# A change to a kernel

A Trainium2 kernel in Tile for eight cores. Each change is traced through the code before it is run; then its result is given, and at the end why.

## The inputs

From the reference program:

~~~python
kernel_name = 'mk_flamingo_gated_d1_seqx_r8_c8734d'
~~~

The reference program's inputs, by name, type and shape, before any split over the cores:

~~~text
x: bfloat16 [16, 128, 256]
ctx_2048: bfloat16 [16, 128, 256]
g_xattn: bfloat16 [1]
g_ffn: bfloat16 [1]
L0_xattn_theta_w: bfloat16 [64, 128]
L0_xattn_theta_b: bfloat16 [64]
L0_xattn_phi_w: bfloat16 [64, 128]
L0_xattn_phi_b: bfloat16 [64]
L0_xattn_g_w: bfloat16 [64, 128]
L0_xattn_g_b: bfloat16 [64]
L0_xattn_ln_gamma: bfloat16 [64, 256]
L0_xattn_ln_beta: bfloat16 [64, 256]
L0_xattn_out_w: bfloat16 [128, 64]
L0_xattn_out_b: bfloat16 [128]
L0_ffn_w_gate: bfloat16 [1024, 256]
L0_ffn_w_up: bfloat16 [1024, 256]
L0_ffn_w_down: bfloat16 [256, 1024]
~~~

## The kernel

This version passes the check below.

~~~python
import concourse.tile as tile
from concourse import bass, mybir
from concourse.libnrt import PhysicalAddress, get_dma_mask_from_physical, logical_to_physical_core_id
from concourse.masks import make_identity
F32 = mybir.dt.float32
BF = mybir.dt.bfloat16
I16 = mybir.dt.int16
OP = mybir.AluOpType
ACT = mybir.ActivationFunctionType
AX = mybir.AxisListType
ET = mybir.EngineType
R = 8
ALL = [list(range(8))]
B2 = 2
EPS = 1e-5
def input_shard_spec():
    ax = ("core_a", "core_b", "hbm")
    return {
        "x": (ax, None, None),
        "ctx_2048": (ax, None, None),
        "L0_ffn_w_gate": (ax, None),
        "L0_ffn_w_up": (ax, None),
        "L0_ffn_w_down": (None, ax),
    }
def kernel(tc: tile.TileContext, ins: dict, outs: list) -> None:
    nc = tc.nc
    out = outs[0]
    V, S, G, T = nc.vector, nc.scalar, nc.gpsimd, nc.tensor
    col = lambda n: ins[n].rearrange("(p o) -> p o", o=1)
    with (
        tc.tile_pool(name="sb", bufs=1) as sb,
        tc.tile_pool(name="psA", bufs=2, space=bass.MemoryType.PSUM) as psA,
        tc.tile_pool(name="psB", bufs=2, space=bass.MemoryType.PSUM) as psB,
        tc.tile_pool(name="psG", bufs=4, space=bass.MemoryType.PSUM) as psG,
    ):
        def t_(shape, dt, name):
            return sb.tile(shape, dt, name=name)
        x_sb = t_([128, B2, 256], BF, "x_sb")
        ctx_sb = t_([128, B2, 256], BF, "ctx_sb")
        wtp = t_([128, 128], BF, "wtp")
        wgu = t_([128, 2, 256], BF, "wgu")
        wdn = t_([128, 2, 128], BF, "wdn")
        gw = t_([64, 128], BF, "gw")
        ow = t_([128, 64], BF, "ow")
        gam = t_([128, 256], BF, "gam")
        bet = t_([128, 256], BF, "bet")
        bias = t_([128, 4], BF, "bias")
        gs = t_([128, 2], BF, "gs")
        nc.sync.dma_start(x_sb[:], ins["x"].rearrange("b d t -> d b t"))
        nc.scalar.dma_start(ctx_sb[:], ins["ctx_2048"].rearrange("b d t -> d b t"))
        nc.sync.dma_start(wgu[:, 0, :], ins["L0_ffn_w_gate"][:, :])
        nc.scalar.dma_start(wgu[:, 1, :], ins["L0_ffn_w_up"][:, :])
        nc.sync.dma_start(wdn[:], ins["L0_ffn_w_down"].rearrange("(c p) i -> p c i", p=128))
        nc.sync.dma_start(ow[:], ins["L0_xattn_out_w"][:, :])
        G.dma_start(wtp[0:64, :], ins["L0_xattn_theta_w"][:, :])
        G.dma_start(wtp[64:128, :], ins["L0_xattn_phi_w"][:, :])
        ident = t_([128, 128], BF, "ident")
        make_identity(nc, ident[:])
        G.dma_start(gw[:], ins["L0_xattn_g_w"][:, :])
        G.dma_start(bias[0:64, 0:1], col("L0_xattn_theta_b"))
        G.dma_start(bias[0:64, 1:2], col("L0_xattn_phi_b"))
        G.dma_start(gs[:, 0:1], col("g_xattn").to_broadcast([128, 1]))
        G.dma_start(gs[:, 1:2], col("g_ffn").to_broadcast([128, 1]))
        for h in range(2):
            nc.sync.dma_start(bias[64 * h:64 * h + 64, 2:3], col("L0_xattn_g_b"))
        nc.sync.dma_start(bias[:, 3:4], col("L0_xattn_out_b"))
        for h in range(2):
            nc.sync.dma_start(gam[64 * h:64 * h + 64, :], ins["L0_xattn_ln_gamma"][:, :])
            nc.sync.dma_start(bet[64 * h:64 * h + 64, :], ins["L0_xattn_ln_beta"][:, :])
        S.preload_act_table_set("natural_log_exp_and_others")
        nident = t_([128, 128], BF, "nident")
        V.tensor_scalar(nident[:], ident[:], -1.0, None, OP.mult)
        ones = t_([128, 128], BF, "ones")
        V.memset(ones[:], 1.0)
        avg = t_([128, 128], F32, "avg")
        V.memset(avg[:], 0.0)
        V.memset(avg[0:64, 0:64], 1.0 / 64)
        V.memset(avg[64:128, 64:128], 1.0 / 64)
        epst = t_([128, 1], F32, "epst")
        V.memset(epst[:], EPS)
        k3 = {}
        for nm_, top in (("a", 1.875), ("w", 1.5)):
            k3[nm_] = t_([128, 3, 1], BF, "k3" + nm_)
            for i, v in enumerate((0.25, top, -top)):
                V.memset(k3[nm_][:, i, :], v)
        g_sb = t_([128, B2, 2, 65], BF, "g_sb")
        V.memset(g_sb[:, :, :, 64:65], 1.0)
        every = t_([128, B2, R, 256], BF, "every")
        G.memset(every[:], 0.0)
        def quant(u, nb, groups, cmul, kk, pre):
            uf = u.rearrange("p (g j n) -> p g j n", g=groups, j=32)
            shp = [128, groups, 32, nb]
            c = t_(shp, BF, pre + "c")
            t = t_(shp, BF, pre + "t")
            m = t_([128, groups, 16, nb], BF, pre + "m")
            lims = t_([128, 3, groups * nb], BF, pre + "lims")
            V.tensor_scalar(c[:].bitcast(I16), uf.bitcast(I16), 0x7F80, None, OP.bitwise_and)
            V.tensor_tensor(m[:], c[:, :, 0:16, :], c[:, :, 16:32, :], OP.max)
            k = 8
            while k >= 1:
                V.tensor_tensor(m[:, :, 0:k, :], m[:, :, 0:k, :], m[:, :, k:2 * k, :], OP.max)
                k //= 2
            if groups == 1:
                eb = m[:, 0, 0:1, :].to_broadcast([128, 3, nb])
                V.tensor_tensor(lims[:], eb, k3[kk][:].to_broadcast([128, 3, nb]), OP.mult)
            else:
                eb = m[:, :, 0, :].unsqueeze(1).to_broadcast([128, 3, groups, nb])
                V.tensor_tensor(lims[:].rearrange("p a (g n) -> p a g n", g=groups), eb,
                                k3[kk][:].unsqueeze(3).to_broadcast([128, 3, groups, nb]), OP.mult)
            lim = lambda i: lims[:, i, :].rearrange("p (g o n) -> p g o n", g=groups, o=1).to_broadcast(shp)
            V.tensor_tensor(c[:], c[:], lim(0), OP.max)
            V.tensor_tensor(t[:], uf, lim(1), OP.min)
            V.tensor_scalar(c[:], c[:], cmul, None, OP.mult)
            V.tensor_tensor(t[:], t[:], lim(2), OP.max)
            V.tensor_tensor(t[:], t[:], c[:], OP.add)
            return t[:].rearrange("p g j n -> p (g j n)"), c[:].rearrange("p g j n -> p (g j n)")
        def qtrans(ps, tf, cf, k, sl=None):
            d = slice(k * 128, (k + 1) * 128)
            T.matmul(ps[:, d], tf[:, d], ident[:], start=True, stop=False)
            T.matmul(ps[:, d], cf[:, d], nident[:], start=False, stop=True)
        st = t_([128, B2, 6], F32, "st")
        mv = t_([128, B2, 2], F32, "mv")
        rs = t_([128, B2], F32, "rs")
        for b in range(B2):
            V.bn_stats(st[:, b, :], x_sb[:, b, :])
        for b in range(B2):
            V.bn_aggr(mv[:, b, :], st[:, b, :])
        S.activation(rs[:], mv[:, :, 1], ACT.Ln, bias=epst[:])
        S.activation(rs[:], rs[:], ACT.Exp, scale=-0.5)
        xn = t_([128, B2, 256], BF, "xn")
        for b in range(B2):
            V.tensor_scalar(xn[:, b, :], x_sb[:, b, :], mv[:, b, 0:1], rs[:, b:b + 1], OP.subtract, OP.mult)
        aw = psA.tile([128, 512], BF, tag="A", name="aw")
        T.transpose(aw[:, 0:128], wtp[:], ident[:])
        T.transpose(aw[:, 128:192], gw[:], ident[0:64, 0:64])
        wA = t_([128, 192], BF, "wA")
        S.activation(wA[:, 0:128], aw[:, 0:128], ACT.Copy)
        S.activation(wA[:, 128:192], aw[:, 128:192], ACT.Copy)
        b3 = t_([128, 4], F32, "b3")
        V.tensor_copy(b3[0:64, 0:2], bias[0:64, 0:2])
        thp = psB.tile([64, 512], F32, tag="B", name="thp")
        T.matmul(thp[:], wA[:, 0:64], ctx_sb[:].rearrange("p b t -> p (b t)"), start=True, stop=True)
        theta = t_([64, B2, 256], BF, "theta")
        S.activation(theta[:].rearrange("p b t -> p (b t)"), thp[:], ACT.Identity, bias=b3[0:64, 0:1])
        php = psB.tile([64, B2, 256], F32, tag="B", name="php")
        phi = t_([64, B2, 256], BF, "phi")
        gp = psA.tile([128, B2, 2, 64], F32, tag="A", name="gp")
        for b in range(B2):
            T.matmul(php[:, b, :], wA[:, 64:128], xn[:, b, :], start=True, stop=True)
        S.activation(phi[:, 0, :], php[:, 0, :], ACT.Identity, bias=b3[0:64, 1:2])
        V.tensor_scalar(phi[:, 1, :], php[:, 1, :], b3[0:64, 1:2], None, OP.add)
        for b in range(B2):
            for k in range(2):
                T.matmul(gp[:, b, k, :], xn[:, b, k * 128:(k + 1) * 128], wA[:, 128:192], start=True, stop=True)
        S.activation(g_sb[:, :, :, 0:64], gp[:], ACT.Copy)
        nm = t_([128, B2, 2], F32, "nm")
        dg = t_([128, B2, 2, 128], BF, "dg")
        pT = t_([128, B2, 2, 256], BF, "pT")
        tx = psA.tile([128, B2, 2, 65], F32, tag="A", name="tx")
        scs, sTs = [], []
        for b in range(B2):
            sc = psG.tile([128, 2, 256], F32, tag="G", name="sc")
            for k in range(2):
                T.matmul(sc[:, k, :], theta[:, b, k * 128:(k + 1) * 128], phi[:, b, :], start=True, stop=True)
            scs.append(sc)
        for b in range(B2):
            V.tensor_reduce(nm[:, b, :], scs[b][:], AX.X, OP.max, negate=True)
            V.tensor_scalar(dg[:, b, 0, :], ident[:], nm[:, b, 0:1], None, OP.mult)
            S.activation(dg[:, b, 1, :], ident[:], ACT.Copy, scale=nm[:, b, 1:2])
            sT = psG.tile([128, 2, 256], F32, tag="G", name="sT")
            for k in range(2):
                T.matmul(sT[:, k, :], phi[:, b, k * 128:(k + 1) * 128], theta[:, b, :], start=True, stop=False)
                for m in range(2):
                    T.matmul(sT[:, k, m * 128:(m + 1) * 128], ones[:], dg[:, b, m, :], start=False, stop=(m == 1))
            S.activation(pT[:, b], sT[:], ACT.Exp)
            for m in range(2):
                for k in range(2):
                    T.matmul(tx[:, b, m, :], pT[:, b, k, m * 128:(m + 1) * 128], g_sb[:, b, k, :],
                             start=(k == 0), stop=(k == 1))
        rsum = t_([128, B2, 2, 1], F32, "rsum")
        txn = t_([128, 2, B2, 64], BF, "txn")
        V.tensor_copy(b3[:, 2:4], bias[:, 2:4])
        for b in range(B2):
            V.reciprocal(rsum[:, b], tx[:, b, :, 64:65])
            V.tensor_tensor(txn[:, :, b, :], tx[:, b, :, 0:64], rsum[:, b].to_broadcast([128, 2, 64]), OP.mult)
        txs = psB.tile([128, 256], F32, tag="B", name="txs")
        for m in range(2):
            T.matmul(txs[:, m * 128:(m + 1) * 128], txn[:, m].rearrange("p b l -> p (b l)"), ident[:],
                     start=True, stop=True)
        st2 = t_([128, 6], F32, "st2")
        V.bn_stats(st2[:], txs[:])
        mv2 = t_([128, 2], F32, "mv2")
        V.bn_aggr(mv2[:], st2[:])
        V.tensor_tensor(mv2[:, 0:1], mv2[:, 0:1], b3[:, 2:3], OP.add)
        V.scalar_tensor_tensor(mv2[:, 1:2], mv2[:, 0:1], mv2[:, 0:1], mv2[:, 1:2], OP.mult, OP.add)
        av = psA.tile([128, 2], F32, tag="A", name="av")
        T.matmul(av[:], avg[:], mv2[:], start=True, stop=True)
        avs = t_([128, 2], F32, "avs")
        V.tensor_copy(avs[:], av[:])
        mub = t_([128, 1], F32, "mub")
        nvr = t_([128, 1], F32, "nvr")
        V.scalar_tensor_tensor(nvr[:], avs[:, 0:1], avs[:, 0:1], avs[:, 1:2], OP.mult, OP.subtract)
        r2 = t_([128, 1], F32, "r2")
        S.activation(r2[:], nvr[:], ACT.Ln, bias=epst[:], scale=-1.0)
        S.activation(r2[:], r2[:], ACT.Exp, scale=-0.5)
        V.tensor_tensor(mub[:], avs[:, 0:1], b3[:, 2:3], OP.subtract)
        h1 = t_([128, 256], F32, "h1")
        V.scalar_tensor_tensor(h1[:], txs[:], mub[:], gam[:], OP.subtract, OP.mult)
        V.scalar_tensor_tensor(h1[:], h1[:], r2[:], bet[:], OP.mult, OP.add)
        h2 = t_([128, 256], BF, "h2")
        S.activation(h2[:], h1[:], ACT.Relu)
        th = t_([128, 2], F32, "th")
        S.activation(th[:], gs[:], ACT.Exp, scale=2.0)
        G.tensor_scalar(th[:], th[:], 1.0, None, OP.add)
        V.reciprocal(th[:], th[:])
        G.tensor_scalar(th[:], th[:], -2.0, 1.0, OP.mult, OP.add)
        xpc = t_([128, B2, 256], F32, "xpc")
        thb = t_([128, 1], F32, "thb")
        G.tensor_tensor(thb[:], th[:, 0:1], b3[:, 3:4], OP.mult)
        G.tensor_scalar(xpc[:], ctx_sb[:], th[:, 0:1], thb[:], OP.mult, OP.add)
        G.tensor_tensor(xpc[:], xpc[:], x_sb[:], OP.add)
        owp = psB.tile([128, 128], BF, tag="B", name="owp")
        for h in range(2):
            T.transpose(owp[64 * h:64 * h + 64, :], ow[:], ident[:])
        owT = t_([128, 128], BF, "owT")
        S.activation(owT[:], owp[:], ACT.Copy)
        wT = t_([128, 768], BF, "wT")
        wall = t_([128, R, 768], BF, "wall")
        wperm = t_([128, 768], BF, "wperm")
        G.tensor_copy(wperm[:, 0:512].rearrange("p (m j n) -> p m j n", m=2, j=32),
                      wgu[:].rearrange("p m (n j) -> p m j n", j=32))
        G.tensor_copy(wperm[:, 512:768].rearrange("p (m j n) -> p m j n", m=2, j=32),
                      wdn[:].rearrange("p m (n j) -> p m j n", j=32))
        tg_, cg_ = quant(wperm[:, 0:512], 8, 2, 96.0, "w", "wg")
        td_, cd_ = quant(wperm[:, 512:768], 4, 2, 96.0, "w", "wd")
        ps = psA.tile([128, 512], F32, tag="A", name="wps")
        for k in range(4):
            qtrans(ps, tg_, cg_, k)
        S.activation(wT[:, 0:512].rearrange("p (m j n) -> p m j n", m=4, j=32),
                     ps[:].rearrange("p (m n j) -> p m j n", m=4, j=32), ACT.Copy)
        ps = psA.tile([128, 512], F32, tag="A", name="wps2")
        for k in range(2):
            qtrans(ps, td_, cd_, k)
        S.activation(wT[:, 512:768], ps[:, 0:256], ACT.Copy)
        with tc.collective(replica_groups=ALL, shared_outs=[wall[:]], sems=1) as cc:
            (recv,) = cc.sems
            inc = cc.remote_dma_broadcast_einops(wall[:], wT[:], remote_sem=recv, repeat="R p f -> S p R f")
            cc.wait_inc(recv, inc, acquire=[wall[:]])
        fin = t_([128, B2, 256], BF, "fin")
        x1 = t_([128, B2, 256], F32, "x1")
        st3 = t_([128, B2, 6], F32, "st3")
        mv3 = t_([128, B2, 2], F32, "mv3")
        r3 = t_([128, B2], F32, "r3")
        for b in range(B2):
            wt = psA.tile([128, 256], F32, tag="A", name="wt")
            T.matmul(wt[:], owT[64 * b:64 * b + 64, :], h2[64 * b:64 * b + 64, :], start=True, stop=True)
            V.scalar_tensor_tensor(x1[:, b, :], wt[:], th[:, 0:1], xpc[:, b, :], OP.mult, OP.add)
            V.bn_stats(st3[:, b, :], x1[:, b, :])
            V.bn_aggr(mv3[:, b, :], st3[:, b, :])
            S.activation(r3[:, b:b + 1], mv3[:, b, 1:2], ACT.Ln, bias=epst[:])
            S.activation(r3[:, b:b + 1], r3[:, b:b + 1], ACT.Exp, scale=-0.5)
        xqTs = []
        for b in range(B2):
            n = f"b{b}"
            xq = t_([128, 256], BF, n + "xq")
            V.tensor_scalar(xq[:].rearrange("p (j n) -> p j n", j=32), x1[:, b, :].rearrange("p (n j) -> p j n", j=32),
                            mv3[:, b, 0:1], r3[:, b:b + 1], OP.subtract, OP.mult)
            tf, cf = quant(xq[:], 8, 1, 24.0, "a", n + "q")
            qT = psA.tile([128, 256], F32, tag="A", name="qT")
            for k in range(2):
                qtrans(qT, tf, cf, k)
            xqT = t_([128, 256], BF, n + "xqT")
            S.activation(xqT[:], qT[:], ACT.Copy)
            xqTs.append(xqT)
        for b in range(B2):
            n = f"b{b}"
            xqT = xqTs[b]
            u_ = t_([128, 1024], BF, n + "u")
            for hh in range(2):
                gg = psG.tile([128, 512], F32, tag="G", name="gg")
                uu = psG.tile([128, 512], F32, tag="G", name="uu")
                for (dst, off) in ((gg, 0), (uu, 256)):
                    for k in range(2):
                        T.matmul(dst[:], xqT[:, k * 128:(k + 1) * 128],
                                 wall[:, hh * 4:(hh + 1) * 4, off + k * 128:off + (k + 1) * 128],
                                 start=(k == 0), stop=(k == 1))
                sl_ = t_([128, 512], BF, n + f"sl{hh}")
                S.activation(sl_[:], gg[:], ACT.Silu)
                V.tensor_tensor(u_[:, hh * 512:(hh + 1) * 512], sl_[:], uu[:], OP.mult)
            halves = [(0, 8)] if b == 0 else [(0, 4), (4, 8)]
            dn = psB.tile([128, 256], F32, tag="B", name="dn")
            for (lo, hi) in halves:
                ti, ci = quant(u_[:, lo * 128:hi * 128], 4, hi - lo, 24.0, "a", n + f"i{lo}")
                for q in range(lo, hi, 4):
                    iT = psA.tile([128, 512], F32, tag="A", name="iT")
                    for k in range(4):
                        kk = q - lo + k
                        d = slice(k * 128, (k + 1) * 128)
                        s_ = slice(kk * 128, (kk + 1) * 128)
                        T.matmul(iT[:, d], ti[:, s_], ident[:], start=True, stop=False)
                        T.matmul(iT[:, d], ci[:, s_], nident[:], start=False, stop=True)
                    iTs = t_([128, 512], BF, n + f"iTs{q}")
                    S.activation(iTs[:], iT[:], ACT.Copy)
                    for k in range(4):
                        T.matmul(dn[:], iTs[:, k * 128:(k + 1) * 128], wall[:, q + k, 512:768],
                                 start=(q + k == 0), stop=(q + k == 7))
            V.scalar_tensor_tensor(fin[:, b, :], dn[:], th[:, 1:2], x1[:, b, :], OP.mult, OP.add)
            with tc.collective(replica_groups=ALL, shared_outs=[every[:]], sems=1, alternate_barrier_sems=True) as cc:
                (recv,) = cc.sems
                for arm in tc.SwitchCoreId([ET.Pool], n=128):
                    rank = arm.logical % R
                    phys = lambda r: logical_to_physical_core_id(arm.logical - rank + r, arm.node_id_4)
                    masks = [get_dma_mask_from_physical(phys(r), phys(0)) for r in range(R)]
                    if rank == 0:
                        cc.wait_entry_barrier(synchronizes=[every[:]])
                        cc.wait_inc(recv, sum(bin(m).count('1') for m in masks[1:]), acquire=[every[:]])
                        continue
                    pa0 = PhysicalAddress.from_phys(
                        phys(0), node_id=arm.node_id_4)
                    cc.remote_dma(every[:, b, rank, :], fin[:, b, :], remote_sem=recv, pid=pa0.pnc,
                                  routing_id=pa0.rid, dma_engine_mask=masks[rank])
            nc.sync.dma_start(out[b:b + 1, :, :].rearrange("n o t -> o n t"), fin[:, b:b + 1, :])
            nc.sync.dma_start(out[b + 2:16:2, :, :].rearrange("n o t -> o n t"), every[:, b, 1:R, :])
~~~

## The check

Each version is built for the chip and then run in the instruction-level simulator with its race detector on. The run must end, and the outputs must be finite and agree with the reference within bounds. A version can fail by a data race, a semaphore race, a deadlock, NaN or inf, wrong values, a read of memory that it has not written, or a refusal by the build. The simulator fills memory that was never written with NaN and refuses most reads of bytes that still belong to an earlier tile. Tile gives a tile its slot at its first write; tiles of one tag take their slots in the order in which the code first writes them, while other ready work may be reordered; a deadlock over slots is found when the kernel is built. The race detector takes semaphore waits and drains, with what follows from them, as order. Queue order serves between TensorE's matmuls and transposes, except in the row-tile case below; on another engine it does not order a compute instruction's write after an earlier compute instruction's read, whatever the distance. It also counts as data races, when nothing orders them, two engines on one PSUM bank and 32-partition quadrant, reads included; two matmuls from different row tiles of one tiling mode into one bank and quadrant; and two Pool instructions in which different Q7 cores both read or both write the same 16 partitions, the cores being counted from each operand's start partition. A wait on an engine's compute instruction covers its earlier compute instructions. Most reads of SBUF or PSUM bytes last written under another tensor's name are refused, padding included.

## Change 1, to the kernel above

~~~diff
--- before.py
+++ after.py
@@ -26,11 +26,12 @@
     nc = tc.nc
     out = outs[0]
     V, S, G, T = nc.vector, nc.scalar, nc.gpsimd, nc.tensor
-    col = lambda n: ins[n].rearrange("(p o) -> p o", o=1)
+    row = lambda n: ins[n].rearrange("(o p) -> o p", o=1)
     with (
         tc.tile_pool(name="sb", bufs=1) as sb,
         tc.tile_pool(name="psA", bufs=2, space=bass.MemoryType.PSUM) as psA,
-        tc.tile_pool(name="psB", bufs=2, space=bass.MemoryType.PSUM) as psB,
+        tc.tile_pool(name="psB", bufs=1, space=bass.MemoryType.PSUM) as psB,
+        tc.tile_pool(name="psX", bufs=1, space=bass.MemoryType.PSUM) as psX,
         tc.tile_pool(name="psG", bufs=4, space=bass.MemoryType.PSUM) as psG,
     ):
         def t_(shape, dt, name):
@@ -44,38 +45,33 @@
         ow = t_([128, 64], BF, "ow")
         gam = t_([128, 256], BF, "gam")
         bet = t_([128, 256], BF, "bet")
-        bias = t_([128, 4], BF, "bias")
+        brow = t_([1, 320], BF, "brow")
         gs = t_([128, 2], BF, "gs")
-        nc.sync.dma_start(x_sb[:], ins["x"].rearrange("b d t -> d b t"))
-        nc.scalar.dma_start(ctx_sb[:], ins["ctx_2048"].rearrange("b d t -> d b t"))
-        nc.sync.dma_start(wgu[:, 0, :], ins["L0_ffn_w_gate"][:, :])
-        nc.scalar.dma_start(wgu[:, 1, :], ins["L0_ffn_w_up"][:, :])
-        nc.sync.dma_start(wdn[:], ins["L0_ffn_w_down"].rearrange("(c p) i -> p c i", p=128))
-        nc.sync.dma_start(ow[:], ins["L0_xattn_out_w"][:, :])
-        G.dma_start(wtp[0:64, :], ins["L0_xattn_theta_w"][:, :])
-        G.dma_start(wtp[64:128, :], ins["L0_xattn_phi_w"][:, :])
         ident = t_([128, 128], BF, "ident")
         make_identity(nc, ident[:])
+        nc.sync.dma_start(x_sb[:], ins["x"].rearrange("b d t -> d b t"))
+        nc.sync.dma_start(wtp[0:64, :], ins["L0_xattn_theta_w"][:, :])
+        nc.sync.dma_start(wtp[64:128, :], ins["L0_xattn_phi_w"][:, :])
+        nc.sync.dma_start(ctx_sb[:], ins["ctx_2048"].rearrange("b d t -> d b t"))
+        nc.sync.dma_start(wgu[:, 0, :], ins["L0_ffn_w_gate"][:, :])
+        nc.sync.dma_start(wgu[:, 1, :], ins["L0_ffn_w_up"][:, :])
+        nc.sync.dma_start(wdn[:], ins["L0_ffn_w_down"].rearrange("(c p) i -> p c i", p=128))
+        G.dma_start(brow[:, 0:64], row("L0_xattn_theta_b"))
+        G.dma_start(brow[:, 64:128], row("L0_xattn_phi_b"))
         G.dma_start(gw[:], ins["L0_xattn_g_w"][:, :])
-        G.dma_start(bias[0:64, 0:1], col("L0_xattn_theta_b"))
-        G.dma_start(bias[0:64, 1:2], col("L0_xattn_phi_b"))
-        G.dma_start(gs[:, 0:1], col("g_xattn").to_broadcast([128, 1]))
-        G.dma_start(gs[:, 1:2], col("g_ffn").to_broadcast([128, 1]))
-        for h in range(2):
-            nc.sync.dma_start(bias[64 * h:64 * h + 64, 2:3], col("L0_xattn_g_b"))
-        nc.sync.dma_start(bias[:, 3:4], col("L0_xattn_out_b"))
+        G.dma_start(brow[:, 128:192], row("L0_xattn_g_b"))
+        G.dma_start(gs[:, 0:1], ins["g_xattn"].rearrange("(p o) -> p o", o=1).to_broadcast([128, 1]))
+        G.dma_start(gs[:, 1:2], ins["g_ffn"].rearrange("(p o) -> p o", o=1).to_broadcast([128, 1]))
+        nc.sync.dma_start(ow[:], ins["L0_xattn_out_w"][:, :])
+        nc.sync.dma_start(brow[:, 192:320], row("L0_xattn_out_b"))
         for h in range(2):
             nc.sync.dma_start(gam[64 * h:64 * h + 64, :], ins["L0_xattn_ln_gamma"][:, :])
             nc.sync.dma_start(bet[64 * h:64 * h + 64, :], ins["L0_xattn_ln_beta"][:, :])
         S.preload_act_table_set("natural_log_exp_and_others")
-        nident = t_([128, 128], BF, "nident")
-        V.tensor_scalar(nident[:], ident[:], -1.0, None, OP.mult)
-        ones = t_([128, 128], BF, "ones")
+        ones = t_([128, 512], BF, "ones")
         V.memset(ones[:], 1.0)
-        avg = t_([128, 128], F32, "avg")
-        V.memset(avg[:], 0.0)
-        V.memset(avg[0:64, 0:64], 1.0 / 64)
-        V.memset(avg[64:128, 64:128], 1.0 / 64)
+        avg = t_([128, 64], F32, "avg")
+        V.memset(avg[:], 1.0 / 128)
         epst = t_([128, 1], F32, "epst")
         V.memset(epst[:], EPS)
         k3 = {}
@@ -85,9 +81,12 @@
                 V.memset(k3[nm_][:, i, :], v)
         g_sb = t_([128, B2, 2, 65], BF, "g_sb")
         V.memset(g_sb[:, :, :, 64:65], 1.0)
+        nident, i24, ni24 = (t_([128, 128], BF, n) for n in ("nident", "i24", "ni24"))
+        V.tensor_scalar(nident[:], ident[:], -1.0, None, OP.mult)
+        V.tensor_scalar(i24[:], ident[:], 24.0, None, OP.mult)
+        V.tensor_scalar(ni24[:], ident[:], -24.0, None, OP.mult)
         every = t_([128, B2, R, 256], BF, "every")
-        G.memset(every[:], 0.0)
-        def quant(u, nb, groups, cmul, kk, pre):
+        def limits(u, nb, groups, kk, pre):
             uf = u.rearrange("p (g j n) -> p g j n", g=groups, j=32)
             shp = [128, groups, 32, nb]
             c = t_(shp, BF, pre + "c")
@@ -110,14 +109,20 @@
             lim = lambda i: lims[:, i, :].rearrange("p (g o n) -> p g o n", g=groups, o=1).to_broadcast(shp)
             V.tensor_tensor(c[:], c[:], lim(0), OP.max)
             V.tensor_tensor(t[:], uf, lim(1), OP.min)
+            V.tensor_tensor(t[:], t[:], lim(2), OP.max)
+            return t, c
+        flat = lambda a: a[:].rearrange("p g j n -> p (g j n)")
+        def quant(u, nb, groups, cmul, kk, pre):
+            t, c = limits(u, nb, groups, kk, pre)
             V.tensor_scalar(c[:], c[:], cmul, None, OP.mult)
-            V.tensor_tensor(t[:], t[:], lim(2), OP.max)
             V.tensor_tensor(t[:], t[:], c[:], OP.add)
-            return t[:].rearrange("p g j n -> p (g j n)"), c[:].rearrange("p g j n -> p (g j n)")
-        def qtrans(ps, tf, cf, k, sl=None):
+            return flat(t), flat(c)
+        def qtrans(ps, tf, cf, k, j=None):
+            j = k if j is None else j
             d = slice(k * 128, (k + 1) * 128)
-            T.matmul(ps[:, d], tf[:, d], ident[:], start=True, stop=False)
-            T.matmul(ps[:, d], cf[:, d], nident[:], start=False, stop=True)
+            e = slice(j * 128, (j + 1) * 128)
+            T.matmul(ps[:, d], tf[:, e], ident[:], start=True, stop=False)
+            T.matmul(ps[:, d], cf[:, e], nident[:], start=False, stop=True)
         st = t_([128, B2, 6], F32, "st")
         mv = t_([128, B2, 2], F32, "mv")
         rs = t_([128, B2], F32, "rs")
@@ -136,33 +141,37 @@
         wA = t_([128, 192], BF, "wA")
         S.activation(wA[:, 0:128], aw[:, 0:128], ACT.Copy)
         S.activation(wA[:, 128:192], aw[:, 128:192], ACT.Copy)
-        b3 = t_([128, 4], F32, "b3")
-        V.tensor_copy(b3[0:64, 0:2], bias[0:64, 0:2])
-        thp = psB.tile([64, 512], F32, tag="B", name="thp")
-        T.matmul(thp[:], wA[:, 0:64], ctx_sb[:].rearrange("p b t -> p (b t)"), start=True, stop=True)
+        thp = psG.tile([64, 512], F32, tag="G", name="thp")
+        T.matmul(thp[:], wA[:, 0:64], ctx_sb[:].rearrange("p b t -> p (b t)"), start=True, stop=False)
+        T.matmul(thp[:], brow[:, 0:64], ones[0:1, :], start=False, stop=True)
         theta = t_([64, B2, 256], BF, "theta")
-        S.activation(theta[:].rearrange("p b t -> p (b t)"), thp[:], ACT.Identity, bias=b3[0:64, 0:1])
-        php = psB.tile([64, B2, 256], F32, tag="B", name="php")
+        S.activation(theta[:].rearrange("p b t -> p (b t)"), thp[:], ACT.Copy)
+        php = psG.tile([64, B2, 256], F32, tag="G", name="php")
         phi = t_([64, B2, 256], BF, "phi")
         gp = psA.tile([128, B2, 2, 64], F32, tag="A", name="gp")
         for b in range(B2):
-            T.matmul(php[:, b, :], wA[:, 64:128], xn[:, b, :], start=True, stop=True)
-        S.activation(phi[:, 0, :], php[:, 0, :], ACT.Identity, bias=b3[0:64, 1:2])
-        V.tensor_scalar(phi[:, 1, :], php[:, 1, :], b3[0:64, 1:2], None, OP.add)
+            T.matmul(php[:, b, :], wA[:, 64:128], xn[:, b, :], start=True, stop=False)
+            T.matmul(php[:, b, :], brow[:, 64:128], ones[0:1, 0:256], start=False, stop=True)
+        S.activation(phi[:, 0, :], php[:, 0, :], ACT.Copy)
+        V.tensor_copy(phi[:, 1, :], php[:, 1, :])
         for b in range(B2):
             for k in range(2):
-                T.matmul(gp[:, b, k, :], xn[:, b, k * 128:(k + 1) * 128], wA[:, 128:192], start=True, stop=True)
+                T.matmul(gp[:, b, k, :], xn[:, b, k * 128:(k + 1) * 128], wA[:, 128:192], start=True, stop=False)
+                T.matmul(gp[:, b, k, :], ones[0:1, 0:128], brow[:, 128:192], start=False, stop=True)
         S.activation(g_sb[:, :, :, 0:64], gp[:], ACT.Copy)
         nm = t_([128, B2, 2], F32, "nm")
         dg = t_([128, B2, 2, 128], BF, "dg")
         pT = t_([128, B2, 2, 256], BF, "pT")
         tx = psA.tile([128, B2, 2, 65], F32, tag="A", name="tx")
-        scs, sTs = [], []
+        scs = []
         for b in range(B2):
             sc = psG.tile([128, 2, 256], F32, tag="G", name="sc")
             for k in range(2):
                 T.matmul(sc[:, k, :], theta[:, b, k * 128:(k + 1) * 128], phi[:, b, :], start=True, stop=True)
             scs.append(sc)
+        rsum = t_([128, B2, 2, 1], F32, "rsum")
+        txn = t_([128, B2, 2, 64], BF, "txn")
+        st2 = t_([128, B2, 6], F32, "st2")
         for b in range(B2):
             V.tensor_reduce(nm[:, b, :], scs[b][:], AX.X, OP.max, negate=True)
             V.tensor_scalar(dg[:, b, 0, :], ident[:], nm[:, b, 0:1], None, OP.mult)
@@ -171,66 +180,73 @@
             for k in range(2):
                 T.matmul(sT[:, k, :], phi[:, b, k * 128:(k + 1) * 128], theta[:, b, :], start=True, stop=False)
                 for m in range(2):
-                    T.matmul(sT[:, k, m * 128:(m + 1) * 128], ones[:], dg[:, b, m, :], start=False, stop=(m == 1))
+                    T.matmul(sT[:, k, m * 128:(m + 1) * 128], ones[:, 0:128], dg[:, b, m, :],
+                             start=False, stop=(m == 1))
             S.activation(pT[:, b], sT[:], ACT.Exp)
             for m in range(2):
                 for k in range(2):
                     T.matmul(tx[:, b, m, :], pT[:, b, k, m * 128:(m + 1) * 128], g_sb[:, b, k, :],
                              start=(k == 0), stop=(k == 1))
-        rsum = t_([128, B2, 2, 1], F32, "rsum")
-        txn = t_([128, 2, B2, 64], BF, "txn")
-        V.tensor_copy(b3[:, 2:4], bias[:, 2:4])
+        txs = psA.tile([128, 256], F32, tag="A", name="txs")
+        mv2 = t_([128, B2, 2], F32, "mv2")
+        av = psB.tile([128, 2], F32, tag="B", name="av")
         for b in range(B2):
             V.reciprocal(rsum[:, b], tx[:, b, :, 64:65])
-            V.tensor_tensor(txn[:, :, b, :], tx[:, b, :, 0:64], rsum[:, b].to_broadcast([128, 2, 64]), OP.mult)
-        txs = psB.tile([128, 256], F32, tag="B", name="txs")
-        for m in range(2):
-            T.matmul(txs[:, m * 128:(m + 1) * 128], txn[:, m].rearrange("p b l -> p (b l)"), ident[:],
-                     start=True, stop=True)
-        st2 = t_([128, 6], F32, "st2")
-        V.bn_stats(st2[:], txs[:])
-        mv2 = t_([128, 2], F32, "mv2")
-        V.bn_aggr(mv2[:], st2[:])
-        V.tensor_tensor(mv2[:, 0:1], mv2[:, 0:1], b3[:, 2:3], OP.add)
-        V.scalar_tensor_tensor(mv2[:, 1:2], mv2[:, 0:1], mv2[:, 0:1], mv2[:, 1:2], OP.mult, OP.add)
-        av = psA.tile([128, 2], F32, tag="A", name="av")
-        T.matmul(av[:], avg[:], mv2[:], start=True, stop=True)
+            V.tensor_tensor(txn[:, b], tx[:, b, :, 0:64], rsum[:, b].to_broadcast([128, 2, 64]), OP.mult)
+            V.bn_stats(st2[:, b, :], txn[:, b].rearrange("p m l -> p (m l)"))
+            V.bn_aggr(mv2[:, b, :], st2[:, b, :])
+            V.scalar_tensor_tensor(mv2[:, b, 1:2], mv2[:, b, 0:1], mv2[:, b, 0:1], mv2[:, b, 1:2], OP.mult, OP.add)
+            for m in range(2):
+                T.matmul(txs[64 * b:64 * b + 64, m * 128:(m + 1) * 128], txn[:, b, m, :], ident[:],
+                         start=True, stop=True)
+            T.matmul(av[64 * b:64 * b + 64, :], avg[:], mv2[:, b, :], start=True, stop=True)
         avs = t_([128, 2], F32, "avs")
         V.tensor_copy(avs[:], av[:])
-        mub = t_([128, 1], F32, "mub")
         nvr = t_([128, 1], F32, "nvr")
         V.scalar_tensor_tensor(nvr[:], avs[:, 0:1], avs[:, 0:1], avs[:, 1:2], OP.mult, OP.subtract)
         r2 = t_([128, 1], F32, "r2")
         S.activation(r2[:], nvr[:], ACT.Ln, bias=epst[:], scale=-1.0)
         S.activation(r2[:], r2[:], ACT.Exp, scale=-0.5)
-        V.tensor_tensor(mub[:], avs[:, 0:1], b3[:, 2:3], OP.subtract)
         h1 = t_([128, 256], F32, "h1")
-        V.scalar_tensor_tensor(h1[:], txs[:], mub[:], gam[:], OP.subtract, OP.mult)
-        V.scalar_tensor_tensor(h1[:], h1[:], r2[:], bet[:], OP.mult, OP.add)
         h2 = t_([128, 256], BF, "h2")
-        S.activation(h2[:], h1[:], ACT.Relu)
+        V.scalar_tensor_tensor(h1[:], txs[:], avs[:, 0:1], gam[:], OP.subtract, OP.mult)
+        V.scalar_tensor_tensor(h2[:], h1[:], r2[:], bet[:], OP.mult, OP.add)
+        V.tensor_scalar(h2[:], h2[:], 0.0, None, OP.max)
         th = t_([128, 2], F32, "th")
         S.activation(th[:], gs[:], ACT.Exp, scale=2.0)
         G.tensor_scalar(th[:], th[:], 1.0, None, OP.add)
         V.reciprocal(th[:], th[:])
         G.tensor_scalar(th[:], th[:], -2.0, 1.0, OP.mult, OP.add)
-        xpc = t_([128, B2, 256], F32, "xpc")
-        thb = t_([128, 1], F32, "thb")
-        G.tensor_tensor(thb[:], th[:, 0:1], b3[:, 3:4], OP.mult)
-        G.tensor_scalar(xpc[:], ctx_sb[:], th[:, 0:1], thb[:], OP.mult, OP.add)
-        G.tensor_tensor(xpc[:], xpc[:], x_sb[:], OP.add)
+        thh = t_([128, 1], BF, "thh")
+        thl = t_([128, 1], F32, "thl")
+        thI = t_([128, 2, 128], BF, "thI")
+        tob = t_([1, 128], BF, "tob")
+        owT = t_([128, 128], BF, "owT")
+        G.tensor_copy(thh[:], th[:, 0:1])
+        G.tensor_tensor(thl[:], th[:, 0:1], thh[:], OP.subtract)
+        G.tensor_scalar(thI[:, 0, :], ident[:], th[:, 0:1], None, OP.mult)
+        G.tensor_scalar(thI[:, 1, :], ident[:], thl[:], None, OP.mult)
+        G.tensor_scalar(tob[:], brow[:, 192:320], th[0:1, 0:1], None, OP.mult)
         owp = psB.tile([128, 128], BF, tag="B", name="owp")
         for h in range(2):
             T.transpose(owp[64 * h:64 * h + 64, :], ow[:], ident[:])
-        owT = t_([128, 128], BF, "owT")
-        S.activation(owT[:], owp[:], ACT.Copy)
+        S.activation(owT[:], owp[:], ACT.Copy, scale=th[:, 0:1])
+        x1 = psX.tile([128, B2, 256], F32, tag="X", name="x1")
+        for b in range(B2):
+            T.matmul(x1[:, b, :], ident[:], x_sb[:, b, :], start=True, stop=False)
+            for i in range(2):
+                T.matmul(x1[:, b, :], thI[:, i, :], ctx_sb[:, b, :], start=False, stop=False)
+            T.matmul(x1[:, b, :], tob[:], ones[0:1, 0:256], start=False, stop=False)
+            T.matmul(x1[:, b, :], owT[64 * b:64 * b + 64, :], h2[64 * b:64 * b + 64, :], start=False, stop=True)
         wT = t_([128, 768], BF, "wT")
-        wall = t_([128, R, 768], BF, "wall")
+        wall = t_([128, R, 512], BF, "wall")
+        walld = t_([128, R, 256], BF, "walld")
         wperm = t_([128, 768], BF, "wperm")
         G.tensor_copy(wperm[:, 0:512].rearrange("p (m j n) -> p m j n", m=2, j=32),
                       wgu[:].rearrange("p m (n j) -> p m j n", j=32))
         G.tensor_copy(wperm[:, 512:768].rearrange("p (m j n) -> p m j n", m=2, j=32),
                       wdn[:].rearrange("p m (n j) -> p m j n", j=32))
+        G.memset(every[:].rearrange("p b r t -> p (b r t)").bitcast(F32), 0.0)
         tg_, cg_ = quant(wperm[:, 0:512], 8, 2, 96.0, "w", "wg")
         td_, cd_ = quant(wperm[:, 512:768], 4, 2, 96.0, "w", "wd")
         ps = psA.tile([128, 512], F32, tag="A", name="wps")
@@ -238,27 +254,28 @@
             qtrans(ps, tg_, cg_, k)
         S.activation(wT[:, 0:512].rearrange("p (m j n) -> p m j n", m=4, j=32),
                      ps[:].rearrange("p (m n j) -> p m j n", m=4, j=32), ACT.Copy)
-        ps = psA.tile([128, 512], F32, tag="A", name="wps2")
+        ps = psB.tile([128, 512], F32, tag="B", name="wps2")
         for k in range(2):
             qtrans(ps, td_, cd_, k)
         S.activation(wT[:, 512:768], ps[:, 0:256], ACT.Copy)
-        with tc.collective(replica_groups=ALL, shared_outs=[wall[:]], sems=1) as cc:
-            (recv,) = cc.sems
-            inc = cc.remote_dma_broadcast_einops(wall[:], wT[:], remote_sem=recv, repeat="R p f -> S p R f")
-            cc.wait_inc(recv, inc, acquire=[wall[:]])
+        cctx = tc.collective(replica_groups=ALL, shared_outs=[wall[:], walld[:], every[:]], sems=4)
+        cc = cctx.__enter__()
+        sg, sd, sf0, sf1 = cc.sems
+        ig = cc.remote_dma_broadcast_einops(wall[:], wT[:, 0:512], remote_sem=sg, repeat="R p f -> S p R f")
+        id_ = cc.remote_dma_broadcast_einops(walld[:], wT[:, 512:768], remote_sem=sd, repeat="R p f -> S p R f")
+        cc.wait_inc(sg, ig, acquire=[wall[:]])
+        cc.wait_inc(sd, id_, acquire=[walld[:]])
         fin = t_([128, B2, 256], BF, "fin")
-        x1 = t_([128, B2, 256], F32, "x1")
         st3 = t_([128, B2, 6], F32, "st3")
         mv3 = t_([128, B2, 2], F32, "mv3")
         r3 = t_([128, B2], F32, "r3")
         for b in range(B2):
-            wt = psA.tile([128, 256], F32, tag="A", name="wt")
-            T.matmul(wt[:], owT[64 * b:64 * b + 64, :], h2[64 * b:64 * b + 64, :], start=True, stop=True)
-            V.scalar_tensor_tensor(x1[:, b, :], wt[:], th[:, 0:1], xpc[:, b, :], OP.mult, OP.add)
             V.bn_stats(st3[:, b, :], x1[:, b, :])
             V.bn_aggr(mv3[:, b, :], st3[:, b, :])
             S.activation(r3[:, b:b + 1], mv3[:, b, 1:2], ACT.Ln, bias=epst[:])
             S.activation(r3[:, b:b + 1], r3[:, b:b + 1], ACT.Exp, scale=-0.5)
+        junk = t_([128, 1], F32, "junk")
+        S.activation(junk[:], r3[:, 1:2], ACT.Silu)
         xqTs = []
         for b in range(B2):
             n = f"b{b}"
@@ -272,11 +289,11 @@
             xqT = t_([128, 256], BF, n + "xqT")
             S.activation(xqT[:], qT[:], ACT.Copy)
             xqTs.append(xqT)
-        for b in range(B2):
-            n = f"b{b}"
+        dn = psB.tile([128, B2, 256], F32, tag="B", name="dn")
+        for b in range(B2):
             xqT = xqTs[b]
-            u_ = t_([128, 1024], BF, n + "u")
             for hh in range(2):
+                n = f"b{b}h{hh}"
                 gg = psG.tile([128, 512], F32, tag="G", name="gg")
                 uu = psG.tile([128, 512], F32, tag="G", name="uu")
                 for (dst, off) in ((gg, 0), (uu, 256)):
@@ -284,40 +301,43 @@
                         T.matmul(dst[:], xqT[:, k * 128:(k + 1) * 128],
                                  wall[:, hh * 4:(hh + 1) * 4, off + k * 128:off + (k + 1) * 128],
                                  start=(k == 0), stop=(k == 1))
-                sl_ = t_([128, 512], BF, n + f"sl{hh}")
+                sl_ = t_([128, 512], BF, n + "sl")
+                up_ = t_([128, 512], BF, n + "up")
+                u_ = t_([128, 512], BF, n + "u")
                 S.activation(sl_[:], gg[:], ACT.Silu)
-                V.tensor_tensor(u_[:, hh * 512:(hh + 1) * 512], sl_[:], uu[:], OP.mult)
-            halves = [(0, 8)] if b == 0 else [(0, 4), (4, 8)]
-            dn = psB.tile([128, 256], F32, tag="B", name="dn")
-            for (lo, hi) in halves:
-                ti, ci = quant(u_[:, lo * 128:hi * 128], 4, hi - lo, 24.0, "a", n + f"i{lo}")
-                for q in range(lo, hi, 4):
-                    iT = psA.tile([128, 512], F32, tag="A", name="iT")
-                    for k in range(4):
-                        kk = q - lo + k
-                        d = slice(k * 128, (k + 1) * 128)
-                        s_ = slice(kk * 128, (kk + 1) * 128)
-                        T.matmul(iT[:, d], ti[:, s_], ident[:], start=True, stop=False)
-                        T.matmul(iT[:, d], ci[:, s_], nident[:], start=False, stop=True)
-                    iTs = t_([128, 512], BF, n + f"iTs{q}")
-                    S.activation(iTs[:], iT[:], ACT.Copy)
-                    for k in range(4):
-                        T.matmul(dn[:], iTs[:, k * 128:(k + 1) * 128], wall[:, q + k, 512:768],
-                                 start=(q + k == 0), stop=(q + k == 7))
-            V.scalar_tensor_tensor(fin[:, b, :], dn[:], th[:, 1:2], x1[:, b, :], OP.mult, OP.add)
-            with tc.collective(replica_groups=ALL, shared_outs=[every[:]], sems=1, alternate_barrier_sems=True) as cc:
-                (recv,) = cc.sems
-                for arm in tc.SwitchCoreId([ET.Pool], n=128):
-                    rank = arm.logical % R
-                    phys = lambda r: logical_to_physical_core_id(arm.logical - rank + r, arm.node_id_4)
-                    masks = [get_dma_mask_from_physical(phys(r), phys(0)) for r in range(R)]
-                    if rank == 0:
-                        cc.wait_entry_barrier(synchronizes=[every[:]])
-                        cc.wait_inc(recv, sum(bin(m).count('1') for m in masks[1:]), acquire=[every[:]])
-                        continue
-                    pa0 = PhysicalAddress.from_phys(
-                        phys(0), node_id=arm.node_id_4)
-                    cc.remote_dma(every[:, b, rank, :], fin[:, b, :], remote_sem=recv, pid=pa0.pnc,
-                                  routing_id=pa0.rid, dma_engine_mask=masks[rank])
+                S.activation(up_[:], uu[:], ACT.Copy)
+                V.tensor_tensor(u_[:], sl_[:], up_[:], OP.mult)
+                t, c = limits(u_[:], 4, 4, "a", n + "i")
+                tf, cf = flat(t), flat(c)
+                cT = psA.tile([128, 512], F32, tag="A", name="cT")
+                tT = psA.tile([128, 512], F32, tag="A", name="tT")
+                cs, ts = t_([128, 512], BF, n + "cs"), t_([128, 512], BF, n + "ts")
+                ks = [slice(k * 128, (k + 1) * 128) for k in range(4)]
+                for d in ks:
+                    T.matmul(cT[:, d], cf[:, d], ni24[:], start=True, stop=True)
+                for d in ks:
+                    T.matmul(tT[:, d], cf[:, d], i24[:], start=True, stop=False)
+                    T.matmul(tT[:, d], tf[:, d], ident[:], start=False, stop=True)
+                S.activation(cs[:], cT[:], ACT.Copy)
+                S.activation(ts[:], tT[:], ACT.Copy)
+                for i, src in enumerate((cs, ts)):
+                    for k, d in enumerate(ks):
+                        T.matmul(dn[:, b, :], src[:, d], walld[:, hh * 4 + k, :],
+                                 start=(hh == 0 and i == 0 and k == 0), stop=(hh == 1 and i == 1 and k == 3))
+            d1 = t_([128, 256], F32, f"d1{b}")
+            S.activation(d1[:], dn[:, b, :], ACT.Copy, scale=th[:, 1:2])
+            V.tensor_tensor(fin[:, b, :], d1[:], x1[:, b, :], OP.add)
+            recv = (sf0, sf1)[b]
+            for arm in tc.SwitchCoreId([ET.Pool], n=128):
+                rank = arm.logical % R
+                phys = lambda r: logical_to_physical_core_id(arm.logical - rank + r, arm.node_id_4)
+                masks = [get_dma_mask_from_physical(phys(r), phys(0)) for r in range(R)]
+                if rank == 0:
+                    cc.wait_inc(recv, sum(bin(m).count("1") for m in masks[1:]), acquire=[every[:]])
+                    continue
+                pa0 = PhysicalAddress.from_phys(phys(0), node_id=arm.node_id_4)
+                cc.remote_dma(every[:, b, rank, :], fin[:, b, :], remote_sem=recv, pid=pa0.pnc,
+                              routing_id=pa0.rid, dma_engine_mask=masks[rank])
             nc.sync.dma_start(out[b:b + 1, :, :].rearrange("n o t -> o n t"), fin[:, b:b + 1, :])
             nc.sync.dma_start(out[b + 2:16:2, :, :].rearrange("n o t -> o n t"), every[:, b, 1:R, :])
+        cctx.__exit__(None, None, None)
~~~

### Trace

1. Hunks in order.
- `col` becomes `row`. psB drops to 1 buffer and psX (1 buffer) is added.
- `bias` is replaced by `brow` [1,320]. Loads change queue. `avg` becomes [128,64] of 1/128, `ones` becomes [128,512], and `i24`, `ni24` are new. The memset of `every` moves.
- `quant` is split into `limits` and `quant`; `qtrans` gains `j`.
- Biases enter `thp`, `php` and `gp` by K=1 matmuls. `thp` and `php` move to tag G.
- The norm statistics are taken from `txn`; `txs` moves to tag A and `av` to tag B.
- `x1` becomes a PSUM tile accumulated by TensorE; `thI`, `tob` and a scaled `owT` are new.
- `wall` is split into `wall` and `walld`. One collective with four semaphores stays open to the end.
- FFN: `up_`, `cT`, `tT`, `cs`, `ts`, and one `dn` for both b. `d1` feeds `fin`. The per-b collectives and their entry barrier go.

2. PSUM space. psA 2 + psB 1 + psX 1 + psG 4 = 8 banks, exactly the limit. `x1` is 2·256·4 = 2048 bytes and `dn` is the same: one bank each.

3. Slots, tag A: aw 0, gp 1, tx 0, txs 1, wps 0, qT(b0) 1, qT(b1) 0, then cT/tT alternating. `tx` takes slot 0 after the two `wA` copies and `txs` takes slot 1 after the `g_sb` copy. `wps` needs the `txn` reads, and qT(b0) needs the `h1` read of `txs`. None of these reads depends on a later A tile. Tag B with one slot: av (freed by `avs`), owp (by `owT`), wps2 (by `wT`), dn. Tag G: thp, php, sc0, sc1 fill four; sT0 takes thp's slot after `theta`, sT1 takes php's after `phi`. No cycle over slots.

4. `brow` bytes: 0:64, 64:128, 128:192 and 192:320 are each loaded, 320 in all. The readers are the three bias matmuls and `tob`. Rows are [1,64] and [1,128], matching `row(...)`. The loads that leave the Pool queue have BF destinations, and `x_sb` already uses a plain sync DMA into BF. `b3` and `bias` have no reader left.

5. Bias matmuls. For `thp`: `wA[:, 0:64]` with start=True, then `brow[:, 0:64]` against `ones[0:1, :]`, giving 64×512, one bank. For `php`, b=0 finishes both matmuls before b=1 starts, so the bit clear by b=1's start comes after b=0 is complete. `gp` does likewise for four groups. The K=1 operands start at partition 0, the only small row tile there. These close.

6. Mean and variance. The bias in `g_sb[...,0:64]` is weighted by p and divided by its sum, so `txn` carries it once. Per b, `bn_stats` covers 2·64 = 128 elements on 128 partitions; equal counts, so averaging with 1/128 gives the mean and E[x²] over 64·256 values. `av[64 * b:64 * b + 64]` gets that on the partitions where `txs` holds b's rows. `nvr` = mean² − E[x²], and scale −1 restores the variance. The two b write different quadrants with K=128. Correct.

7. Algebra of `x1`: x + (hi+lo of th)·ctx + th·bias + (th·ow)ᵀh2. `thl = th - thh` keeps the rounding loss of th. `tob` and `owT` are rounded to bf16, a relative error of about 2⁻⁹ on part of the sum, which is small. `h2` rounded before the max with 0 equals rounding after it. `tob` runs on Pool from SBUF at partition 0, and the other new Pool operands also start at partition 0, so cores keep to their own partitions.

8. `x1` order and bits. Is b=0 damaged by b=1's `start=True`? It clears the bank's bits but not the data; b=0's last matmul is written earlier in the code, into the same tile. TensorE matmuls start and complete in program order, and PSUM writes to one bank are kept in queue order. Closed if that order holds.

9. Row tiles in `x1`. `owT[64 * b:64 * b + 64, :]` is K=64 at row 0 for b=0 and at row 64 for b=1, and both outputs now lie in one bank on all quadrants. The kernel before used two `wt` tiles. The Trainium skill's PSUM page says two writes from different row tiles of one tiling mode into one bank and quadrant collide. Are the two adjacent in the stream? Between them stand, in order, `ident` (K=128), two `thI` (K=128) and `tob` (K=1), all into the same bank. The full-height matmuls occupy both row tiles: the first K=64 matmul precedes them on rows 0–63, and the second follows them on rows 64–127. By transitivity the pair is ordered. `tob` against b=1's `owT` is a pair of different tiling modes. This holds if a full-height matmul counts as a link; a purely pairwise test would object. It remains the main risk.

10. `dn` shares a bank between b=0 and b=1: `S.activation(d1[:], dn[:, b, :]...)` for b=0 against b=1's first matmul. Both are accesses to one tile from two engines, so a semaphore separates them, and the read is written first. The accumulation has one start at hh=0, i=0, k=0 and one stop at hh=1, i=1, k=3: 16 matmuls per b.

11. Quantisation. Before: bf16(t+24c) − 24c. Now: `tT` = 24c + t in fp32, rounded to bf16 by the copy into `ts`, and `cs` = −24c exactly, since c is a power of two or a limit of that form. The sum over both sources is the same value; cancellation happens in fp32 at about 24 times the size. The last `limits` order, min then max, is unchanged in effect. `up_` adds one bf16 rounding. Does the ratio stay within bounds? No line shows the bound, but the error is of bf16 size.

12. Operand legality. `fin` adds `d1` (SBUF) and `x1` (PSUM): one PSUM input. `h1` has only `txs` in PSUM. `xq` reads only `x1` there. Pool touches no PSUM. `owT` uses a [128,1] scale. The memset of `every` as F32 covers 4096 BF = 2048 words.

13. Collective. Each core broadcasts `wT[:, 0:512]` on sg and `wT[:, 512:768]` on sd, waited on separately. `sf0` and `sf1` count b=0 and b=1, so rank 0's first wait cannot be met by b=1's increments. The removed `wait_entry_barrier` served a rank that only waited; now every rank sends in this collective, with `every` in its `shared_outs` and the memset before entry. How entry orders this is not printed. b=1's remote write hits `every[:, 1]`, while the b=0 output DMA reads `every[:, 0, 1:R]`: disjoint bytes. Rank 0's Pool waits for the others' `fin`, which needs only weights rank 0 has already sent. No cycle.

14. Weighing. Nothing certain was found. The riskiest access is the b=1 `owT` matmul into `x1`'s bank; the full-height `ident` and `thI` matmuls between the two row tiles close it. If that link is not counted, a data race would be the first failure. The forecast leans towards a pass.

Verdict before the run: it passes the check (chance of passing: 60 in 100).

### Result

The version failed with a data race.

~~~text
concourse.bass_interp.WorkerRaceCondition: Worker process crashed during simulation: 1 (exit code 1), 2 (exit code 1), 3 (exit code 1), 4 (exit code 1), 5 (exit code 1), 6 (exit code 1), 7 (exit code 1), 8 (exit code 1)
Worker 1 raised bass_rust.PsumBankConflict: PSUM bank conflict (core 0): PE WRITE(x1_302) and the earlier PE WRITE(x1_302) both use PSUM bank 3, partitions 0-31, and nothing orders them: the earlier instruction is PE instruction #128 and engine PE is only synchronized with PE instructions through #118. PSUM collision: two Tensor Engine matmuls from different row tiles (stationary operands at SBUF partitions 0 and 64, tiling mode 64x128) write the same PSUM bank quadrant (partitions 0-127 and 0-127) without ordering. The PE array runs different row tiles of one tiling mode concurrently; on trn2 [cut]
Prior Instruction I-307 :  PE Matmult wait:S[DVE_88]>=64 out=[dt.float32@x1_302_set:[[512, 128], [1, 256]]] in=[dt.bfloat16@h2_279_set:[[256, 64], [1, 256]], dt.bfloat16@owT_292_set:[[128, 64], [1, 128]]] start_tensor_calc=False stop_tensor_calc=True tile_size=(64, 128) tile_position=(0, 0) ldweights=False  layer=timed_kernel
Current Instruction I-312 :  PE Matmult out=[dt.float32@x1_302_set+256:[[512, 128], [1, 256]]] in=[dt.bfloat16@h2_279_set+16384:[[256, 64], [1, 256]], dt.bfloat16@owT_292_set+8192:[[128, 64], [1, 128]]] start_tensor_calc=False stop_tensor_calc=True tile_size=(64, 128) tile_position=(64, 0) ldweights=False  update:S[PE_88]+=6 layer=timed_kernel
Prior Instruction Traceback:
File "kernel.py", line 240, in kernel
T.matmul(x1[:, b, :], owT[64 * b:64 * b + 64, :], h2[64 * b:64 * b + 64, :], start=False, stop=True)
~~~

## Trying a fix

Step 9 found this pair and closed it by transitivity. The message names `x1_302`, bank 3, PE #128 against PE known only through #118, with stationary operands at partitions 0 and 64 in mode 64x128. The full-height matmuls do not order them. Giving both products full height removes the row tiles.

~~~diff
--- before.py
+++ after.py
@@ -212,5 +212,8 @@
         V.scalar_tensor_tensor(h1[:], txs[:], avs[:, 0:1], gam[:], OP.subtract, OP.mult)
         V.scalar_tensor_tensor(h2[:], h1[:], r2[:], bet[:], OP.mult, OP.add)
-        V.tensor_scalar(h2[:], h2[:], 0.0, None, OP.max)
+        hz = t_([128, B2, 256], BF, "hz")
+        V.memset(hz[:], 0.0)
+        for b in range(B2):
+            V.tensor_scalar(hz[64 * b:64 * b + 64, b, :], h2[64 * b:64 * b + 64, :], 0.0, None, OP.max)
         th = t_([128, 2], F32, "th")
         S.activation(th[:], gs[:], ACT.Exp, scale=2.0)
@@ -238,5 +241,5 @@
                 T.matmul(x1[:, b, :], thI[:, i, :], ctx_sb[:, b, :], start=False, stop=False)
             T.matmul(x1[:, b, :], tob[:], ones[0:1, 0:256], start=False, stop=False)
-            T.matmul(x1[:, b, :], owT[64 * b:64 * b + 64, :], h2[64 * b:64 * b + 64, :], start=False, stop=True)
+            T.matmul(x1[:, b, :], owT[:], hz[:, b, :], start=False, stop=True)
         wT = t_([128, 768], BF, "wT")
         wall = t_([128, R, 512], BF, "wall")
~~~

Both products now contract over 128 partitions, and the zero half of `hz` cancels the other batch, so the sums are unchanged. The only small row tile left in the bank is `tob` at partition 0, in both batches. `hz` adds 1024 bytes per partition of SBUF. What stays open is what the stop hid: the single collective without the explicit entry wait, and the value bounds after the extra bf16 roundings. A pass is likelier than not. Chance of passing: 76 in 100.

The patched version passed the check.

The run confirms the cause and the patch; the patched version was not run on a chip. This cures the fault: no 64-row contraction into `x1` is left, and no wait was added. It keeps the single-bank `x1` and every part of the change, giving up only the in-place maximum on `h2` for a second tile and a memset. With the other pools as they are, splitting `x1` by b would need a ninth PSUM bank.

## Why change 1 failed

The deciding rule stands in the check: queue order serves between TensorE's matmuls and transposes except across row tiles of one tiling mode that write one bank and quadrant, and only semaphore waits and drains, with what follows from them, count otherwise. Tile adds nothing beyond queue order between two TensorE accesses to one PSUM tile, so the `ident`, `thI` and `tob` matmuls are only queue neighbours.

Before the change the same 64-row slices each wrote their own `wt` tile, and two live tiles never share a bank.

The Trainium skill's PSUM page reports error 1004 for two such writes from four fp32 columns per matmul up, and these write 256. The runs here do not show whether the full-height matmuls in between would keep the two apart on a chip.

The trace in hindsight. Step 9 went wrong. It closed the question with "By transitivity the pair is ordered", although it wrote itself that a pairwise test would object, and the printed code puts only further matmuls on the same queue between the two. Step 14 repeated the assumption in its forecast. Step 8 leaned on program order for the whole of `x1`, which the same exception limits.

Step 13 also misdescribes the collective: "Rank 0's Pool waits" is false. `cc.wait_inc(recv, ...)` executes nothing by default; later accesses to `every`, here each trip's output DMA that reads `every[:, b, 1:R, :]`, wait for the count. That slip did not matter to the result, and the patched version passed with the collective untouched. Step 4 calls the 320 columns of `brow` bytes; they are bf16 elements, 640 bytes, and its coverage count is right in elements. The slot order of step 3 and the eight banks of step 2 recount correctly.

To carry over. When a change merges accumulators into one PSUM bank, compare the start partitions of every contraction under 128 rows: two row tiles of one tiling mode that write the same 32-partition quadrant of that bank need a semaphore wait or drain between them, separate banks or quadrants, operands at the same start partition, or full-height operands. Full-height matmuls queued in between do not count as order for this checker.
